# A change to a kernel

A Trainium2 kernel in raw Bass. Each change is traced through the code before it is run; then its result is given, and at the end why.

## The inputs

The reference program's inputs, by name, type and shape:

~~~text
x: float32 [3125, 256]
src: int32 [50000]
dst: int32 [50000]
edge_weight: float32 [50000]
L0_gnn_W_self: float32 [256, 256]
L0_gnn_W_neigh: float32 [256, 256]
L0_gnn_bias: float32 [256]
L0_ffn_ln_w: float32 [256]
L0_ffn_ln_b: float32 [256]
L0_ffn_W: float32 [256, 256]
L0_ffn_b: float32 [256]
~~~

## The kernel

This version passes the check below. Parts that the changes do not touch are left out, as marked.

~~~python
from contextlib import ExitStack
import concourse.bass as bass
from concourse import mybir
F32 = mybir.dt.float32
F16 = mybir.dt.float16
I32 = mybir.dt.int32
ALU = mybir.AluOpType
ACT = mybir.ActivationFunctionType
AX_X = mybir.AxisListType.X
def gnn_ffn_kernel(nc, x, src, dst, edge_weight, w_self, w_neigh, gnn_bias, ln_w, ln_b, w_ffn, b_ffn, out):
    N, C = x.shape
    E = src.shape[0]
    STEPS = 30
    LN_EPS = 1e-5
# ... lines 15 to 42 stand in the diff
        def sem(name):
# ... lines 44 to 59 stand in the diff
        rows_s = sb("rows_s", [128, 2, EG])
        src_i = sb("src_i", [128, 2, EG], I32)
        tab_cols = sb("tab_cols", [128, 4])
        tab_max = sb("tab_max", [128, 2])
        tab_int = sb("tab_int", [128, 2], I32)
        tab = sb("tab", [1, GROUPS, 2], I32)
        dstT = sb("dstT", [128, GROUPS + 1, 2])
        wT = sb("wT", [128, GROUPS + 1, 2])
        srcT = sb("srcT", [128, GROUPS * 2 + RING], I32)
        idx = sb("idx", [128, RING], I32)
        onehot = sb("onehot", [128, 2, 2, W])
# ... lines 71 to 77 stand in the diff
        wT_all = sb("wT_all", [128, 4, KC, C])
        w16 = sb("w16", [128, 2, KC, C], F16)
        rowsum = sb("rowsum", [128, 3, KC])
        rowmean = sb("rowmean", [128, 3, KC])
        lnw_bc = sb("lnw_bc", [128, C])
# ... lines 83 to 88 stand in the diff
        rstd = sb("rstd", [P, NT])
        ssq = sb("ssq", [P, NT])
        sd = sb("sd", [P, NT])
        var = sb("var", [P, NT])
        shift = sb("shift", [P, NT])
# ... lines 94 to 103 stand in the diff
        s_x = [sem(f"x_loaded_{g}") for g in range(NG)]
        s_par = sem("parameters_loaded")
        s_ident = sem("ident_made")
        s_cst = sem("constants_made")
        s_touch = sem("touch_made")
# ... lines 109 to 116 left out
        s_ln1w = sem("ln1_in_dram")
        s_wTt = sem("weights_transposed")
        s_wTe = sem("weights_evicted")
        s_fold = sem("weights_folded")
        s_bff = sem("ffn_bias_product")
# ... lines 122 to 125 left out
        s_selfe = sem("self_summed")
# ... lines 127 to 132 left out
        s_pad = sem("padding_made")
# ... lines 134 to 136 left out
        s_rw = sem("weight_sums_inverted")
# ... lines 138 to 141 left out
        s_np = sem("neigh_product")
        s_gsum = sem("gnn_row_summed")
        s_ss = sem("row_squares_summed")
        s_var = sem("x_variance_ready")
# ... lines 146 to 207 stand in the diff
            rest = table[RQ * EG:(GROUPS - 1) * EG].rearrange("(r k) -> r k", k=EG)
            eng.dma_start(tile[0:RQ - 1, 1, :], rest).then_inc(s, 16)
            tail = table[(GROUPS - 1) * EG:E].rearrange("(a k) -> a k", a=1)
            eng.dma_start(tile[RQ - 1:RQ, 1, 0:LAST], tail).then_inc(s, 16)
        def fill_edges(eng, table, tile, s):
            fill = table[E - (EG - LAST):E].rearrange("(a k) -> a k", a=1)
            eng.dma_start(tile[RQ - 1:RQ, 1, LAST:EG], fill).then_inc(s, 16)
# ... lines 215 to 221 stand in the diff
                sp.dma_start(w_raw[:, m, :, :], w.rearrange("(k p) c -> p k c", p=128)).then_inc(s_par, 16)
            sp.dma_start(lnw_bc[:], ln_w.rearrange("(a c) -> a c", a=1).broadcast_to([128, C])).then_inc(s_par, 16)
# ... lines 224 to 239 stand in the diff
            nc.gpsimd.memset(ident[:], 0.0).then_inc(s_pool, 1)
            pool.wait_ge(s_pool, 1)
            nc.gpsimd.affine_select(out=ident[:], in_=ident[:], compare_op=ALU.not_equal, fill=1.0, base=0,
                                    pattern=[[-1, 128]], channel_multiplier=1).then_inc(s_ident, 1)
            nc.gpsimd.memset(neighT[:, :, C:C + 1], 1.0 / (SHIFT * C)).then_inc(s_cst, 1)
            nc.gpsimd.iota(iota_f[:], pattern=[[1, SPAN]], base=0, channel_multiplier=0,
# ... lines 246 to 257 left out
            def layer_step(g):
                if g < NG:
                    pool.wait_ge(s_ss, (g + 1) * GT)
                    nc.gpsimd.tensor_scalar(ssq[:, rows_of(g)], ssq[:, rows_of(g)], EPS_NORM ** 2, None, ALU.max).then_inc(s_pool, 1)
                    pool.wait_ge(s_pool, g + 2)
                    nc.gpsimd.tensor_tensor(norm[:, rows_of(g)], ssq[:, rows_of(g)], mhalf[:, :], ALU.pow).then_inc(s_norm, 1)
                if 1 <= g <= NG:
# ... lines 265 to 291 stand in the diff
            fill_edges(act, src, src_i, s_src)
            act.wait_ge(s_dve, 1)
            load_edges(act, edge_weight, rows_w, s_wts)
            def deviation(g):
                act.wait_ge(s_var, g + 1)
                nc.scalar.activation(sd[:, rows_of(g)], var[:, rows_of(g)], ACT.Sqrt).then_inc(s_sd, 1)
            deviation(0)
            for g in range(NG - 1):
                deviation(g + 1)
                act.wait_ge(s_rec, 3 * g + 3)
                for t in range(g * GT, (g + 1) * GT):
                    nc.scalar.activation(work[:, t, :], x_sb[:, t, :], ACT.Identity, bias=shift[:, t:t + 1],
                                         scale=rstd[:, t:t + 1]).then_inc(s_ln1, 1)
# ... lines 305 to 320 left out
            def first_rows(g):
                act.wait_ge(s_shift, g + 1)
                for t in range(g * GT, (g + 1) * GT):
                    ins = nc.scalar.activation(y_sb[:, t, :], x_sb[:, t, :], ACT.Identity, bias=shift[:, t:t + 1],
                                               scale=rstd[:, t:t + 1])
                ins.then_inc(s_first, 1)
            def layer_step(g):
                if g < NG:
# ... lines 329 to 365 stand in the diff
            nc.vector.memset(wT[:, GROUPS, :], 0.0).then_inc(s_pad, 1)
            nc.vector.memset(tab_max[:], 0.0).then_inc(s_xnum, 1)
            def group_tables():
# ... lines 369 to 375 left out
                for q in range(2):
                    nc.vector.tensor_scalar(rows_d[0:RQ, q, :], rows_d[0:RQ, q, :], tab_cols[0:RQ, q:q + 1], None,
                                            ALU.subtract).then_inc(s_tabE, 1)
                dve.wait_ge(s_tabE, 6)
                nc.vector.tensor_scalar(small_i[0:RQ, 0, 0:2], tab_int[0:RQ, :], W_SHIFT, None,
                                        ALU.arith_shift_right).then_inc(s_tabE, 1)
                dve.wait_ge(s_tabE, 7)
# ... lines 383 to 389 stand in the diff
                for t in tiles:
                    nc.vector.bn_aggr(mv[:, t, :], st[:, t, :]).then_inc(s_stat0, 1)
                dve.wait_ge(s_stat0, (g + 1) * 2 * GT)
                nc.vector.tensor_scalar(var[:, rows_of(g)], mv[:, rows_of(g), 1], LN_EPS, None, ALU.add).then_inc(s_var, 1)
            def x_factors(g):
                rows = rows_of(g)
# ... lines 396 to 424 left out
            nc.vector.tensor_copy(dstT[:, 0:GROUPS, :].rearrange("p g h -> p h g"),
                                  psA[:, 1, 0:per].rearrange("p (h g) -> p h g", h=2)).then_inc(s_tabE, 1)
            dve.wait_ge(s_tabT, 2)
            nc.vector.tensor_copy(tab[:, :, :].rearrange("p g a -> p a g"), psB[0:1, 0, 0:2 * GROUPS].rearrange("p (a g) -> p a g", a=2)).then_inc(s_tabE, 1)
            dve.wait_ge(s_tabT, 3)
# ... lines 430 to 436 stand in the diff
            dve.wait_ge(s_fold, KC + 1)
            nc.vector.tensor_reduce(rowsum[:, 2, :], w_fold[:, :, :], AX_X, ALU.add).then_inc(s_fold, 1)
            dve.wait_ge(s_fold, KC + 2)
            nc.vector.tensor_scalar(rowmean[:, :, :], rowsum[:, :, :], 1.0 / C, None, ALU.mult).then_inc(s_fold, 1)
            dve.wait_ge(s_fold, KC + 3)
            for m in range(2):
                for k in range(KC):
# ... lines 444 to 450 stand in the diff
            dve.wait_ge(s_wTe, 4)
# ... lines 452 to 462 stand in the diff
            entry = [dve.alloc_register(f"vector_entry_{n}") for n in range(2 * RG)]
            dve.reg_mov(extra, 0)
            def make_onehot(o, g, k, s):
                for h in range(2):
                    nc.vector.tensor_scalar(o[:, h, :], iota_f[:, 0:W] if k is None else iota_f[:, bass.ds(k * W, W)],
                                            dstT[:, bass.ds(g, 1), h], wT[:, bass.ds(g, 1), h],
                                            ALU.is_equal, ALU.mult).then_inc(s, 1)
            def add_window(at, slot, s):
                cols = numT[:, :, bass.ds(at, W)]
                nc.vector.tensor_tensor(cols, cols, psB[:, slot, 0:KC * W].rearrange("p (c w) -> p c w", w=W),
                                        ALU.add).then_inc(s, 1)
            def self_sum(t, u):
# ... lines 475 to 481 stand in the diff
                with dve.Fori(first, end) as i:
                    dve.load(entry, tab[0:1, bass.ds(i * RG, RG), :].rearrange("a g b -> a (g b)"))
                    for j in range(RG):
                        g = i * RG + j
# ... lines 486 to 502 left out
                        if j % 2:
                            a = (j // 2) * SEG
                            nc.vector.tensor_copy(idx[:, a:a + SEG],
                                                  srcT[:, bass.ds((i + 1) * RING + a, SEG)]).then_inc(s_idx, 1)
                        if j in SUM_AT[0:tiles]:
                            self_sum(i * 2 + SUM_AT.index(j), SUM_AT.index(j))
# ... lines 509 to 524 stand in the diff
                    nc.vector.scalar_tensor_tensor(out=x_sb[:, t, :], in0=y_sb[:, t, :], scalar=norm[:, t:t + 1],
                                                   in1=x_sb[:, t, :], op0=ALU.mult, op1=ALU.add).then_inc(s_sum, 1)
                for t in range(g * GT, (g + 1) * GT):
                    dve.wait_ge(s_sum, 3 * g * GT + t % GT + 1)
                    nc.vector.bn_stats(st[:, t, :], x_sb[:, t, :]).then_inc(s_sum, 1)
                for t in range(g * GT, (g + 1) * GT):
                    dve.wait_ge(s_sum, (3 * g + 1) * GT + t % GT + 1)
# ... lines 532 to 535 left out
            def first_shift(g):
                dve.wait_ge(s_rstd1, g + 1)
                nc.vector.scalar_tensor_tensor(out=shift[:, rows_of(g)], in0=mv[:, rows_of(g), 0], scalar=-1.0,
                                               in1=rstd[:, rows_of(g)], op0=ALU.mult, op1=ALU.mult).then_inc(s_shift, 1)
            dve.wait_ge(s_selfe, NT + 2)
            def layer_step(g):
                if g < NG:
                    weight_sums(g)
                    layer_sum(g)
                if g >= LEAD:
# ... lines 546 to 616 stand in the diff
                return nc.tensor.transpose(o, i, ident[0:n, 0:n])
            pe.wait_ge(s_ident, 1)
            def transpose_table(o, table):
                for h in range(2):
                    for q in range(2):
                        at = h * GROUPS + q * RQ
                        mm = transpose(o[:, at:at + RQ], table[0:RQ, q, h * 128:(h + 1) * 128], RQ)
                return mm
            pe.wait_ge(s_idxE, 2)
            transpose_table(psA[:, 0, :], rows_s).then_inc(s_idxT, 1)
            pe.wait_ge(s_tabE, 8)
            transpose_table(psA[:, 1, :], rows_d).then_inc(s_tabT, 1)
            for c in range(4):
                mm = transpose(psB[0:1, 0, c * RQ:(c + 1) * RQ], tab_cols[0:RQ, c:c + 1], RQ)
# ... lines 631 to 637 stand in the diff
                if m >= 2:
                    pe.wait_ge(s_wTe, m - 1)
                for ki in range(KC):
                    for ko in range(KC):
                        w = w_raw[:, m, ko, ki * 128:(ki + 1) * 128] if m < 3 else w_fold[:, ko, ki * 128:(ki + 1) * 128]
                        mm = transpose(psB[:, m % 2, ki * C + ko * 128:ki * C + (ko + 1) * 128], w, 128)
                mm.then_inc(s_wTt, 1)
            pe.wait_ge(s_wTe, 4)
# ... lines 646 to 652 stand in the diff
            pe.reg_mov(extra, 0)
            def window(j, s):
                for c in range(KC):
                    for h in range(2):
                        rows = gath[:, 2 * j + h, c * 128:(c + 1) * 128]
                        mm = nc.tensor.matmul(psB[:, j % 2, c * W:(c + 1) * W], rows, onehot[:, j % 2, h, :],
                                              start=(h == 0), stop=(h == 1))
                mm.then_inc(s, 1)
            def self_transposes(t, u):
                pe.wait_ge(s_row, t + 1)
                for k in range(KC):
                    mm = transpose(psA[:, u, k * P:(k + 1) * P], row_slot[:, u, k * 128:(k + 1) * 128], P)
                mm.then_inc(s_xT, 1)
            def self_product(t, u):
                pe.wait_ge(s_xTe, t + 1)
                pe.wait_ge(s_selfe, t + 1)
                for k in range(KC):
                    mm = nc.tensor.matmul(psB[0:P, 2 + u, 0:C], lnT[:, u, k, :], wT_all[:, 0, k, :],
# ... lines 671 to 673 left out
            for first, end, tiles in RUNS:
                with pe.Fori(first, end) as i:
                    pe.load(entry, tab[0:1, bass.ds(i * RG, RG), :].rearrange("a g b -> a (g b)"))
                    for j in range(RG):
# ... lines 678 to 683 left out
                        with pe.If(count > 1):
                            with pe.Fori(1, count) as k:
                                pe.wait_ge(s_xoh, pe.snap(extra, min_val=0, max_val=GROUPS * SPAN // W) * 2 + 2)
# ... lines 687 to 689 left out
                            self_transposes(i * 2 + TRANSPOSE_AT.index(j), TRANSPOSE_AT.index(j))
                        if j in PRODUCT_AT[0:tiles]:
# ... lines 692 to 734 stand in the diff
    import numpy as _np
    import concourse.bacc as _bacc
# ... lines 737 to 748 left out
~~~

## The check

Each version is built for the chip and then run in the instruction-level simulator with its race detector on. The run must end, and the outputs must be finite and agree with the reference within bounds. A version can fail by a data race, a semaphore race, a deadlock, NaN or inf, wrong values, a read of memory that it has not written, or a refusal by the build. The simulator fills memory that was never written with NaN and refuses most reads of bytes that still belong to an earlier tile.

## Change 1, to the kernel above

~~~diff
--- before.py
+++ after.py
@@ -15,28 +15,31 @@
     EPS_WSUM = 1e-8
     EPS_NORM = 1e-12
     Y_SCALE = 100.0
-    P = 125
-    NT = N // P
-    PT = 128
+    P = 112
+    NT = -(-N // P)
     KC = C // 128
-    GT = 5
+    GT = 4
     NG = NT // GT
+    B = GT * P
+    FULL = (NT - 1) * P
+    TAIL = N - FULL
+    TAIL_A = 96
     W = 64
     W_SHIFT = 6
     EG = 256
     RQ = 98
     GROUPS = 2 * RQ
     LAST = E - (GROUPS - 1) * EG
-    SPAN = NT * PT
+    SPAN = 3200
     SHIFT = 0.25
     RING = 28
     RG = RING // 2
     SEG = 4
     SEGS = RING // SEG
     BODIES = GROUPS // RG
-    assert GT == 5 and SPAN >= N + W and N == NT * P and NT == NG * GT and C == 256 and 0 < LAST <= EG and E >= EG
-    assert NT * KC * P <= RING * C and GROUPS % RG == 0 and RING % SEG == 0 and 1 << W_SHIFT == W
-    ln1_dram = nc.dram_tensor("ln1_scratch", [N, C], F32, kind="Internal").ap()
+    assert GT == 4 and NG == 7 and SPAN >= N + W and SPAN >= NT * P and NT == NG * GT and C == 256 and 0 < LAST <= EG
+    assert GROUPS % RG == 0 and RING % SEG == 0 and 1 << W_SHIFT == W and TAIL_A < TAIL <= P and NT == 2 * BODIES
+    ln1_dram = nc.dram_tensor("ln1_scratch", [NT * P, C], F32, kind="Internal").ap()
     with ExitStack() as ctx:
         def sb(name, shape, dt=F32):
             return ctx.enter_context(nc.sbuf_tensor(name, shape, dt))
@@ -44,16 +47,22 @@
             return ctx.enter_context(nc.semaphore(name))
         x_sb = sb("x_sb", [P, NT, C])
         y_sb = sb("y_sb", [P, NT, C])
-        work = sb("work", [P, NT, C])
+        work_all = sb("work", [128, NT, C])
+        work = work_all[0:P, :, :]
         gath = sb("gath", [128, RING, C])
-        hT = gath[:, :, :].rearrange("p r c -> p (r c)").bitcast(F16)[:, 0:NT * KC * 2 * PT].rearrange(
-            "p (t k s n) -> p t k s n", t=NT, k=KC, s=2)[:, :, :, :, 0:P]
         row_slot = sb("row_slot", [P, 2, C])
         lnT = sb("lnT", [128, 2, KC, P])
         numT = sb("numT", [128, KC, SPAN])
-        h16 = numT[0:P, :, :].rearrange("p a c -> p (a c)").bitcast(F16)[:, 0:NT * 2 * C].rearrange(
-            "p (s t c) -> p s t c", t=NT, s=2)
         iota_f = sb("iota_f", [128, SPAN])
+        gath_flat = gath[:, :, :].rearrange("p r c -> p (r c)")
+        uT = gath_flat[:, 0:2 * KC * B].rearrange("p (r k n) -> p r k n", r=2, k=KC)
+        sqT = gath_flat[:, 2 * KC * B:4 * KC * B].rearrange("p (r k n) -> p r k n", r=2, k=KC)
+        loT = gath_flat[:, 4 * KC * B:RING * C].bitcast(F16)[:, 0:NG * KC * B].rearrange(
+            "p (g k n) -> p g k n", g=NG, k=KC)
+        hiT = iota_f[:, :].bitcast(F16)[:, 0:NG * KC * B].rearrange("p (g k n) -> p g k n", g=NG, k=KC)
+        sT = numT[:, :, :].rearrange("p k n -> p (k n)")[:, 0:NG * KC * B].rearrange("p (g k n) -> p g k n", g=NG, k=KC)
+        hnT = work_all[:, :, :].rearrange("p t c -> p (t c)")[:, 0:NG * KC * B].rearrange(
+            "p (g k n) -> p g k n", g=NG, k=KC)
         small_i = sb("small_i", [128, 2, EG], I32)
         rows_w = sb("rows_w", [128, 2, EG])
         rows_d = sb("rows_d", [128, 2, EG])
@@ -71,7 +80,7 @@
         touch = sb("touch", [128, 1])
         touched = sb("touched", [128, 1])
         ident = sb("ident", [128, 128])
-        ident16 = sb("ident16", [128, 128], F16)
+        ones_c = sb("ones_c", [128, 2, 32])
         neighT = sb("neighT", [128, KC, C + 1])
         w_raw = sb("w_raw", [128, 3, KC, C])
         w_fold = sb("w_fold", [128, KC, C])
@@ -83,6 +92,14 @@
         bias_bc = sb("bias_bc", [P, C])
         bff_bc = sb("bff_bc", [P, C])
         lnb_col = sb("lnb_col", [128, KC])
+        bff_col = sb("bff_col", [128, KC])
+        bcol = sb("bcol", [128, KC])
+        b100 = sb("b100", [128, KC])
+        zero_col = sb("zero_col", [128, 1])
+        sums = sb("sums", [128, 2, P])
+        mean2 = sb("mean2", [P, 2, GT])
+        vstep = sb("vstep", [P, 2, GT])
+        rstep = sb("rstep", [P, 2, GT])
         lnb_mat = sb("lnb_mat", [128, KC, P])
         st = sb("st", [P, NT, 6])
         mv = sb("mv", [P, NT, 2])
@@ -94,10 +111,15 @@
         norm = sb("norm", [P, NT])
         wsum = sb("wsum", [P, NT])
         mhalf = sb("mhalf", [P, GT])
-        var_step = sb("var_step", [P, NG, 4, GT])
-        ZB = 5
-        psA = ctx.enter_context(nc.psum_tensor("psA", [128, 3, 512], F32))
-        psB = ctx.enter_context(nc.psum_tensor("psB", [128, ZB, 512], F32))
+        ZB = 4
+        ps = ctx.enter_context(nc.psum_tensor("ps", [128, 8, 512], F32))
+        psA = ps[:, 0:3, :]
+        psB = ps[:, 3:8, :]
+        psN = ps[:, 4:8, :]
+        psZ = ps[:, 0:4, :]
+        psF = ps[:, 4:6, :]
+        psS = ps[:, 6, 0:P]
+        psV = ps[0:P, 7, 0:128]
         s_dst = sem("dst_loaded")
         s_src = sem("src_loaded")
         s_wts = sem("edge_weights_loaded")
@@ -146,62 +168,66 @@
         s_sd = sem("deviation_ready")
         s_rec = sem("x_rstd_ready")
         s_first = sem("first_rows_ready")
-        s_y = sem("rows_ready")
-        s_tanh = sem("tanh_ready")
-        s_u = [sem(f"u_ready_{g}") for g in range(NG)]
+        s_w16 = sem("split_weights_ready")
+        s_xb = sem("bias_added_to_residual")
+        s_z = [sem(f"z_chunk_{c}_ready") for c in range(KC)]
+        s_tanh = [sem(f"tanh_chunk_{c}_ready") for c in range(KC)]
+        s_u = [sem(f"u_chunk_{c}_ready") for c in range(KC)]
         s_silu = sem("silu_ready")
-        s_w16 = sem("split_weights_ready")
-        s_hi = [sem(f"high_part_ready_{g}") for g in range(NG)]
+        s_sq = sem("squares_ready")
+        s_sum2 = sem("column_sums_ready")
+        s_sume = sem("column_sums_evicted")
+        s_sumT = sem("column_sums_transposed")
+        s_m2 = sem("squared_means_ready")
+        s_v = sem("variances_ready")
+        s_rs = sem("rstd_ready")
+        s_fac = sem("factors_spread")
+        s_hn = sem("normalized_ready")
+        s_hi = sem("high_part_ready")
         s_lo = sem("low_part_ready")
-        s_bn = sem("stats_ready")
-        s_rstd = sem("rstd_ready")
-        s_dev = sem("variance_chain")
-        s_vare = sem("variance_ready")
         s_pool = sem("pool_chain")
-        s_hT = sem("h_transposed")
-        s_hTe = sem("hT_evicted")
-        s_z = sem("ffn_product")
+        s_zr = sem("last_product_rows")
         s_res = sem("result_ready")
         s_out = sem("out_written")
         block = ctx.enter_context(nc.Block())
-        x_dram = x.rearrange("(t p) c -> p t c", p=P)
-        ln1_out = ln1_dram.rearrange("(t p) c -> p t c", p=P)
-        out_dram = out.rearrange("(t p) c -> p t c", p=P)
-        psT = psA[:, :, :].rearrange("p b c -> p (b c)").bitcast(F16).rearrange("p (m n) -> p m n", n=PT)
-        PAIRS = [(0, 2), (2, 4), (4, 5)]
-        NP = len(PAIRS)
-        HI_ON_ACT = (0, 2, 4)
-        U_ON_POOL = (2, 4)
-        K_END = STEPS * NG
+        K_LAST = STEPS * NG
+        K_END = K_LAST + NG
+        UNROLL = 2 * NG
         FOLDED = KC + 3 + 4 * KC
         LEAD = 2
-        LAG = 4
         def rows_of(g):
             return slice(g * GT, (g + 1) * GT)
-        def z_bank(g, n):
-            return (g * NP + n) % ZB
-        def before(k, g, d, start, end):
-            if end and g - d >= 0:
-                return None
-            if start and g - d < 0:
-                return None
-            return k - d, (g - d) % NG
-        def ffn_slots(eng, slot, layer_step=None):
+        def move_rows(eng, dram, tile, g, s, store):
+            def move(d, t):
+                if store:
+                    eng.dma_start(d, t).then_inc(s, 16)
+                else:
+                    eng.dma_start(t, d).then_inc(s, 16)
+            full = dram[0:FULL, :].rearrange("(t p) c -> p t c", p=P)
+            if g < NG - 1:
+                move(full[:, rows_of(g), :], tile[:, rows_of(g), :])
+            else:
+                move(full[:, g * GT:NT - 1, :], tile[:, g * GT:NT - 1, :])
+                move(dram[FULL:FULL + TAIL_A, :], tile[0:TAIL_A, NT - 1, :])
+                move(dram[FULL + TAIL_A:N, :], tile[TAIL_A:TAIL, NT - 1, :])
+        def ffn_slots(slot, eng, layer_step=None):
             if layer_step:
-                for i in range(LEAD):
+                for i in range(NG + LEAD):
                     layer_step(i)
-            for g in range(NG):
-                if layer_step:
-                    layer_step(g + LEAD)
-                slot(g, g, True, False)
-            with eng.Fori(1, STEPS) as it:
-                for g in range(NG):
-                    slot(it * NG + g, g, False, False)
-            for g in range(LAG):
-                slot(K_END + g, g, False, True)
-        RUNS = [(0, NT // 2, 2), (NT // 2, NT // 2 + 1, 1), (NT // 2 + 1, BODIES, 0)]
+            for q in range(NG):
+                slot(q, q)
+            with eng.Fori(0, (STEPS - 2) // 2) as it:
+                for i in range(NG, NG + UNROLL):
+                    slot(it * UNROLL + i, i)
+            for q in range(K_LAST - NG, K_END):
+                slot(q, q)
+        def lagged(q, d):
+            return not isinstance(q, int) or 0 <= q - d < K_LAST
+        def wait_block(eng, s, q, d):
+            if not isinstance(q, int) or q - d >= 0:
+                eng.wait_ge(s, q - d + 1 if isinstance(q, int) else q + (1 - d))
+        RUNS = [(0, BODIES, 2)]
         TRANSPOSE_AT, PRODUCT_AT, SUM_AT = (2, 9), (4, 11), (5, 12)
-        assert NT % 2 == 1 and BODIES > NT // 2 + 1
         def load_edges(eng, table, tile, s):
             full = table[0:RQ * EG].rearrange("(r k) -> r k", k=EG)
             eng.dma_start(tile[0:RQ, 0, :], full).then_inc(s, 16)
@@ -215,7 +241,9 @@
         @block.sync
         def _(sp):
             for g in range(NG):
-                sp.dma_start(x_sb[:, g * GT:(g + 1) * GT, :], x_dram[:, g * GT:(g + 1) * GT, :]).then_inc(s_x[g], 16)
+                if g == NG - 1:
+                    sp.wait_ge(s_touch, 2)
+                move_rows(sp, x, x_sb, g, s_x[g], False)
             load_edges(sp, dst, small_i, s_dst)
             fill_edges(sp, dst, small_i, s_dst)
             for m, w in enumerate((w_self, w_neigh, w_ffn)):
@@ -224,16 +252,18 @@
             sp.dma_start(bias_bc[:], gnn_bias.rearrange("(a c) -> a c", a=1).broadcast_to([P, C])).then_inc(s_par, 16)
             sp.dma_start(bff_bc[:], b_ffn.rearrange("(a c) -> a c", a=1).broadcast_to([P, C])).then_inc(s_par, 16)
             sp.dma_start(lnb_col[:], ln_b.rearrange("(k p) -> p k", p=128), allow_slow_non_contiguous=True).then_inc(s_par, 16)
+            sp.dma_start(bff_col[:], b_ffn.rearrange("(k p) -> p k", p=128), allow_slow_non_contiguous=True).then_inc(s_par, 16)
+            ln1_out = ln1_dram.rearrange("(t p) c -> p t c", p=P)
             for g in range(NG):
                 if g < NG - 1:
                     sp.wait_ge(s_ln1, (g + 1) * GT)
                 else:
                     sp.wait_ge(s_ln1v, GT)
-                sp.dma_start(ln1_out[:, g * GT:(g + 1) * GT, :], work[:, g * GT:(g + 1) * GT, :]).then_inc(s_ln1w, 16)
+                sp.dma_start(ln1_out[:, rows_of(g), :], work[:, rows_of(g), :]).then_inc(s_ln1w, 16)
             for g in range(NG):
-                sp.wait_ge(s_res, g + 1)
-                sp.dma_start(out_dram[:, g * GT:(g + 1) * GT, :], y_sb[:, g * GT:(g + 1) * GT, :]).then_inc(s_out, 16)
-            sp.wait_ge(s_out, 16 * NG)
+                sp.wait_ge(s_res, 2 * g + 2)
+                move_rows(sp, out, x_sb, g, s_out, True)
+            sp.wait_ge(s_out, 16 * (NG + 2))
             sp.wait_ge(s_ln1w, 16 * NG)
         @block.gpsimd
         def _(pool):
@@ -265,27 +295,27 @@
                     n = g - 1
                     pool.wait_ge(s_var, NG + n + 1)
                     nc.gpsimd.tensor_tensor(rstd[:, rows_of(n)], var[:, rows_of(n)], mhalf[:, :], ALU.pow).then_inc(s_rstd1, 1)
-            def low_part(k, g):
-                pool.wait_ge(s_hi[g], k + (NG - g))
-                nc.gpsimd.tensor_tensor(h16[:, 1, rows_of(g), :], work[:, rows_of(g), :], h16[:, 0, rows_of(g), :],
-                                        ALU.subtract).then_inc(s_lo, 1)
-            def sum_u(k, g):
-                if g in U_ON_POOL:
-                    pool.wait_ge(s_tanh, k + 1)
-                    nc.gpsimd.tensor_tensor(work[:, rows_of(g), :], work[:, rows_of(g), :], y_sb[:, rows_of(g), :],
-                                            ALU.add).then_inc(s_u[g], NG)
-            def rstd_of(k, g):
-                pool.wait_ge(s_vare, k + 1)
-                nc.gpsimd.tensor_tensor(rstd[:, rows_of(g)], var_step[:, g, 3, :], mhalf[:, :], ALU.pow).then_inc(s_rstd, 1)
-            def slot(k, g, start, end):
-                if not end:
-                    sum_u(k, g)
-                if b := before(k, g, 3, start, end):
-                    rstd_of(*b)
-                if b := before(k, g, 1, start, end):
-                    low_part(*b)
+            def bias_residual(g):
+                pool.wait_ge(s_first, g + 1)
+                nc.gpsimd.tensor_tensor(x_sb[:, rows_of(g), :], x_sb[:, rows_of(g), :],
+                                        bff_bc[:, :].unsqueeze(1).broadcast_to([P, GT, C]), ALU.add).then_inc(s_xb, 1)
+            def rstd_of(q, b, r):
+                wait_block(pool, s_v, q, b)
+                wait_block(pool, s_fac, q, b + 2)
+                nc.gpsimd.tensor_tensor(rstep[:, r, :], vstep[:, r, :], mhalf[:, :], ALU.pow).then_inc(s_rs, 1)
+            def low_part(q, b, g):
+                wait_block(pool, s_hn, q, b)
+                wait_block(pool, s_hi, q, b)
+                nc.gpsimd.tensor_tensor(loT[:, g, :, :], hnT[:, g, :, :], hiT[:, g, :, :], ALU.subtract).then_inc(s_lo, 1)
+            def slot(q, i):
+                if isinstance(q, int) and q < NG:
+                    bias_residual(q)
+                if lagged(q, 2):
+                    rstd_of(q, 2, (i - 2) % 2)
+                if lagged(q, 4):
+                    low_part(q, 4, (i - 4) % NG)
             pool.wait_ge(s_cst, 3)
-            ffn_slots(pool, slot, layer_step)
+            ffn_slots(slot, pool, layer_step)
         @block.scalar
         def _(act):
             load_edges(act, src, src_i, s_src)
@@ -329,37 +359,53 @@
                     squares(g)
                 if g >= LEAD:
                     first_rows(g - LEAD)
-            def evict(k, g):
-                act.wait_ge(s_hT, k + 1)
-                nc.scalar.copy(hT[:, rows_of(g), :, :, :].rearrange("p j k s n -> p (j k s) n"),
-                               psT[:, 0:GT * KC * 2, 0:P]).then_inc(s_hTe, 1)
-            def tanh_rows(k, g, start):
-                if start:
-                    act.wait_ge(s_first, g + 1)
-                else:
-                    act.wait_ge(s_y, (k - NG) * NP + (NP + ZB))
-                nc.scalar.activation(work[:, rows_of(g), :], y_sb[:, rows_of(g), :], ACT.Tanh, scale=1.0 / Y_SCALE).then_inc(s_tanh, 1)
-            def silu_rows(k, g):
-                act.wait_ge(s_u[g], k + (NG - g))
-                nc.scalar.activation(work[:, rows_of(g), :], work[:, rows_of(g), :], ACT.Silu, scale=1.0 / Y_SCALE).then_inc(s_silu, 1)
-            def high_part(k, g):
-                if g in HI_ON_ACT:
-                    act.wait_ge(s_silu, k + 1)
-                    act.wait_ge(s_np, NT)
-                    nc.scalar.copy(h16[:, 0, rows_of(g), :], work[:, rows_of(g), :]).then_inc(s_hi[g], NG)
-            def slot(k, g, start, end):
-                if not end:
-                    tanh_rows(k, g, start)
-                if b := before(k, g, 3, start, end):
-                    evict(*b)
-                if b := before(k, g, 1, start, end):
-                    silu_rows(*b)
-                if b := before(k, g, 1, start, end):
-                    high_part(*b)
-            ffn_slots(act, slot, layer_step)
+            def tanh_chunk(q, i, c):
+                wait_block(act, s_z[c], q, 0)
+                first = isinstance(q, int) and q < NG
+                nc.scalar.activation(uT[:, i % 2, c, :], psZ[:, (i % 2) * KC + c, 0:B], ACT.Tanh,
+                                     bias=zero_col[:, 0:1] if first else bcol[:, c:c + 1],
+                                     scale=1.0 / Y_SCALE).then_inc(s_tanh[c], 1)
+            def silu_rows(q, i):
+                for c in range(KC):
+                    wait_block(act, s_u[c], q, 0)
+                wait_block(act, s_hi, q, NG)
+                nc.scalar.activation(sT[:, i % NG, :, :], uT[:, i % 2, :, :], ACT.Silu, scale=1.0 / Y_SCALE).then_inc(s_silu, 1)
+            def square_rows(q, i):
+                wait_block(act, s_silu, q, 0)
+                wait_block(act, s_sum2, q, 2)
+                nc.scalar.activation(sqT[:, i % 2, :, :], sT[:, i % NG, :, :], ACT.Square).then_inc(s_sq, 1)
+            def evict_sums(q, b, r):
+                wait_block(act, s_sum2, q, b)
+                wait_block(act, s_sumT, q, b + 2)
+                nc.scalar.copy(sums[:, r, :], psS).then_inc(s_sume, 1)
+            def square_means(q, b, r):
+                wait_block(act, s_sumT, q, b)
+                wait_block(act, s_v, q, b + 2)
+                nc.scalar.activation(mean2[:, r, :], psV.rearrange("p (j m) -> p j m", j=GT)[:, :, 0],
+                                     ACT.Square).then_inc(s_m2, 1)
+            def slot(q, i):
+                live = lagged(q, 0)
+                if live:
+                    tanh_chunk(q, i, 0)
+                    tanh_chunk(q, i, 1)
+                if lagged(q, 2):
+                    square_means(q, 2, (i - 2) % 2)
+                if live:
+                    silu_rows(q, i)
+                if lagged(q, 1):
+                    evict_sums(q, 1, (i - 1) % 2)
+                if live:
+                    square_rows(q, i)
+            ffn_slots(slot, act, layer_step)
         @block.vector
         def _(dve):
             nc.vector.memset(touch[:], 0.0).then_inc(s_touch, 1)
+            nc.vector.memset(x_sb[:, NT - 1, :], 0.0).then_inc(s_touch, 1)
+            nc.vector.memset(zero_col[:], 0.0).then_inc(s_pad, 1)
+            nc.vector.memset(ones_c[:], 0.0).then_inc(s_pad, 1)
+            dve.wait_ge(s_pad, 2)
+            nc.vector.memset(ones_c[:, 0, 0:16], 1.0 / C).then_inc(s_pad, 1)
+            nc.vector.memset(ones_c[:, 1, 16:32], 1.0 / C).then_inc(s_pad, 1)
             nc.vector.memset(rows_w[:], 0.0).then_inc(s_dve, 1)
             nc.vector.memset(srcT[:], 0).then_inc(s_idxE, 1)
             nc.vector.memset(dstT[:, GROUPS, :], 0.0).then_inc(s_pad, 1)
@@ -383,7 +429,7 @@
                 nc.vector.tensor_scalar(tab_cols[0:RQ, 2:4], small_i[0:RQ, 0, 0:2], 1.0, None, ALU.add).then_inc(s_tabE, 1)
             def x_stats(g):
                 tiles = range(g * GT, (g + 1) * GT)
-                dve.wait_ge(s_x[g], 16)
+                dve.wait_ge(s_x[g], 16 if g < NG - 1 else 48)
                 for t in tiles:
                     nc.vector.bn_stats(st[:, t, :], x_sb[:, t, :]).then_inc(s_stat0, 1)
                 dve.wait_ge(s_stat0, g * 2 * GT + GT)
@@ -430,7 +476,7 @@
             nc.vector.tensor_copy(wT[:, 0:GROUPS, :].rearrange("p g h -> p h g"),
                                   psB[:, 1, 0:per].rearrange("p (h g) -> p h g", h=2)).then_inc(s_tabE, 1)
             dve.wait_ge(s_tabE, 11)
-            dve.wait_ge(s_par, 7 * 16)
+            dve.wait_ge(s_par, 8 * 16)
             for k in range(KC):
                 nc.vector.tensor_tensor(w_fold[:, k, :], w_raw[:, 2, k, :], lnw_bc[:, :], ALU.mult).then_inc(s_fold, 1)
             nc.vector.tensor_reduce(rowsum[:, 0:2, :], w_raw[:, 0:2, :, :], AX_X, ALU.add).then_inc(s_fold, 1)
@@ -444,7 +490,7 @@
                     nc.vector.tensor_scalar(w_raw[:, m, k, :], w_raw[:, m, k, :], rowmean[:, m, k:k + 1], None,
                                             ALU.subtract).then_inc(s_fold, 1)
             for k in range(KC):
-                nc.vector.tensor_scalar(w_fold[:, k, :], w_fold[:, k, :], rowmean[:, 2, k:k + 1], Y_SCALE * float(C) ** 0.5,
+                nc.vector.tensor_scalar(w_fold[:, k, :], w_fold[:, k, :], rowmean[:, 2, k:k + 1], Y_SCALE,
                                         ALU.subtract, ALU.mult).then_inc(s_fold, 1)
             for k in range(KC):
                 nc.vector.tensor_copy(lnb_mat[:, k, :], lnb_col[:, k:k + 1].broadcast_to([128, P])).then_inc(s_fold, 1)
@@ -452,11 +498,12 @@
             nc.vector.tensor_copy(w16[:, 0, :, :], wT_all[:, 3, :, :]).then_inc(s_w16, 1)
             dve.wait_ge(s_w16, 1)
             nc.vector.tensor_tensor(w16[:, 1, :, :], wT_all[:, 3, :, :], w16[:, 0, :, :], ALU.subtract).then_inc(s_w16, 1)
-            nc.vector.tensor_copy(ident16[:, :], ident[:, :]).then_inc(s_w16, 1)
             dve.wait_ge(s_bff, 1)
             nc.vector.tensor_tensor(bff_bc[:, :], bff_bc[:, :], psB[0:P, 0, 0:C], ALU.add).then_inc(s_fold, 1)
-            dve.wait_ge(s_fold, FOLDED + 1)
-            nc.vector.tensor_scalar(bff_bc[:, :], bff_bc[:, :], Y_SCALE, None, ALU.mult).then_inc(s_fold, 1)
+            dve.wait_ge(s_bff, 2)
+            nc.vector.tensor_tensor(bcol[:, :], bff_col[:, :], psB[:, 1, 0:KC], ALU.add).then_inc(s_fold, 1)
+            dve.wait_ge(s_fold, FOLDED + 2)
+            nc.vector.tensor_scalar(b100[:, :], bcol[:, :], Y_SCALE, None, ALU.mult).then_inc(s_fold, 1)
             dve.sem_inc(s_selfe, 2)
             extra = dve.alloc_register("vector_extra_windows")
             column = dve.alloc_register("window_column")
@@ -475,7 +522,7 @@
                 dve.wait_ge(s_self, t + 1)
                 nc.vector.tensor_tensor(y_sb[:, bass.ds(t, 1), :].rearrange("p a c -> p (a c)"), psB[0:P, 2 + u, 0:C],
                                         bias_bc[:, :], ALU.add).then_inc(s_selfe, 1)
-            dve.wait_ge(s_pad, 2)
+            dve.wait_ge(s_pad, 6)
             dve.wait_ge(s_cst, 3)
             make_onehot(onehot[:, 0, :, :], 0, None, s_oh)
             for first, end, tiles in RUNS:
@@ -509,16 +556,14 @@
             def weight_sums(g):
                 rows = rows_of(g)
                 dve.wait_ge(s_np, (g + 1) * GT)
-                nc.vector.tensor_scalar(wsum[:, rows], psB[0:P, :, C], EPS_WSUM, None, ALU.max).then_inc(s_rw, 1)
+                nc.vector.tensor_scalar(wsum[:, rows], psN[0:P, :, C], EPS_WSUM, None, ALU.max).then_inc(s_rw, 1)
                 dve.wait_ge(s_rw, 2 * g + 1)
                 nc.vector.reciprocal(wsum[:, rows], wsum[:, rows]).then_inc(s_rw, 1)
                 dve.wait_ge(s_rw, 2 * g + 2)
             def layer_sum(g):
                 for t in range(g * GT, (g + 1) * GT):
-                    nc.vector.scalar_tensor_tensor(out=y_sb[:, t, :], in0=psB[0:P, t % ZB, 0:C], scalar=wsum[:, t:t + 1],
+                    nc.vector.scalar_tensor_tensor(out=y_sb[:, t, :], in0=psN[0:P, t % ZB, 0:C], scalar=wsum[:, t:t + 1],
                                                    in1=y_sb[:, t, :], op0=ALU.mult, op1=ALU.add).then_inc(s_gsum, 1)
-                if g == NG - 1:
-                    dve.sem_inc(s_y, ZB)
             def residual(g):
                 dve.wait_ge(s_norm, g + 1)
                 for t in range(g * GT, (g + 1) * GT):
@@ -546,71 +591,47 @@
                     first_shift(g - LEAD)
                 if 1 <= g <= NG:
                     residual(g - 1)
-            def sum_u(k, g):
-                if g not in U_ON_POOL:
-                    dve.wait_ge(s_tanh, k + 1)
-                    nc.vector.tensor_tensor(work[:, rows_of(g), :], work[:, rows_of(g), :], y_sb[:, rows_of(g), :],
-                                            ALU.add).then_inc(s_u[g], NG)
-            def high_part(k, g):
-                if g in HI_ON_ACT:
-                    return
-                dve.wait_ge(s_silu, k + 1)
-                dve.wait_ge(s_np, NT)
-                nc.vector.tensor_copy(h16[:, 0, rows_of(g), :], work[:, rows_of(g), :]).then_inc(s_hi[g], NG)
-            def stats(k, g):
-                dve.wait_ge(s_silu, k + 1)
-                for t in range(g * GT, (g + 1) * GT):
-                    nc.vector.bn_stats(st[:, t, :], work[:, t, :]).then_inc(s_bn, 1)
-            def differences(k, g):
-                sg = st[:, rows_of(g), :]
-                dve.wait_ge(s_bn, k * GT + GT)
-                nc.vector.tensor_tensor(var_step[:, g, 0, :], sg[:, :, 1], sg[:, :, 4], ALU.subtract).then_inc(s_dev, 1)
-                nc.vector.scalar_tensor_tensor(out=var_step[:, g, 1, :], in0=sg[:, :, 2], scalar=C * LN_EPS, in1=sg[:, :, 5],
-                                               op0=ALU.add, op1=ALU.add).then_inc(s_dev, 1)
-            def square(k, g):
-                dve.wait_ge(s_dev, k * 3 + 1)
-                nc.vector.scalar_tensor_tensor(out=var_step[:, g, 2, :], in0=var_step[:, g, 0, :], scalar=C / 4.0, in1=var_step[:, g, 0, :],
-                                               op0=ALU.mult, op1=ALU.mult).then_inc(s_dev, 1)
-            def variance(k, g):
-                dve.wait_ge(s_dev, k * 3 + 3)
-                nc.vector.tensor_tensor(var_step[:, g, 3, :], var_step[:, g, 2, :], var_step[:, g, 1, :], ALU.add).then_inc(s_vare, 1)
-            def next_rows(k, g, n):
-                a, b = PAIRS[n]
-                dve.wait_ge(s_z, k * NP + (n + 1))
-                for j in range(a, b):
-                    ins = nc.vector.scalar_tensor_tensor(
-                        out=y_sb[:, g * GT + j, :], in0=psB[0:P, z_bank(g, n), (j - a) * C:(j - a + 1) * C],
-                        scalar=rstd[:, g * GT + j:g * GT + j + 1], in1=bff_bc[:, :], op0=ALU.mult, op1=ALU.add)
-                ins.then_inc(s_y, 1)
-            def result(g):
-                dve.wait_ge(s_y, (K_END - NG + g + 1) * NP + ZB)
-                nc.vector.scalar_tensor_tensor(out=y_sb[:, rows_of(g), :], in0=y_sb[:, rows_of(g), :], scalar=1.0 / Y_SCALE,
-                                               in1=x_sb[:, rows_of(g), :], op0=ALU.mult, op1=ALU.add).then_inc(s_res, 1)
-            def slot(k, g, start, end):
-                if end:
-                    result(g)
-                b2, b3 = before(k, g, 3, start, end), before(k, g, LAG, start, end)
-                if b2:
-                    differences(*b2)
-                if b3:
-                    dve.wait_ge(s_rstd, b3[0] + 1)
-                    next_rows(*b3, 0)
-                if b2:
-                    square(*b2)
-                if b3:
-                    next_rows(*b3, 1)
-                if b2:
-                    variance(*b2)
-                if b3:
-                    next_rows(*b3, 2)
-                if b := before(k, g, 2, start, end):
-                    stats(*b)
-                if not end:
-                    sum_u(k, g)
-                if b := before(k, g, 1, start, end):
-                    high_part(*b)
-            ffn_slots(dve, slot, layer_step)
-            result(NG - 1)
+            def sum_u(q, i, c):
+                wait_block(dve, s_tanh[c], q, 0)
+                first = isinstance(q, int) and q < NG
+                nc.vector.scalar_tensor_tensor(out=uT[:, i % 2, c, :], in0=psZ[:, (i % 2) * KC + c, 0:B],
+                                               scalar=zero_col[:, 0:1] if first else b100[:, c:c + 1],
+                                               in1=uT[:, i % 2, c, :], op0=ALU.add, op1=ALU.add).then_inc(s_u[c], 1)
+            def factors(r):
+                return psF[:, r, 0:B].unsqueeze(1).broadcast_to([128, KC, B])
+            def normalize(q, b, r, g):
+                wait_block(dve, s_fac, q, b)
+                nc.vector.tensor_tensor(hnT[:, g, :, :], sT[:, g, :, :], factors(r), ALU.mult).then_inc(s_hn, 1)
+            def high_part(q, b, r, g):
+                nc.vector.tensor_tensor(hiT[:, g, :, :], sT[:, g, :, :], factors(r), ALU.mult).then_inc(s_hi, 1)
+            def variance(q, b, r):
+                wait_block(dve, s_m2, q, b)
+                wait_block(dve, s_rs, q, b + 2)
+                nc.vector.scalar_tensor_tensor(out=vstep[:, r, :],
+                                               in0=psV.rearrange("p (j m) -> p j m", j=GT)[:, :, 16],
+                                               scalar=LN_EPS, in1=mean2[:, r, :], op0=ALU.add, op1=ALU.subtract).then_inc(s_v, 1)
+            def result(g, n):
+                dve.wait_ge(s_zr, g * 2 + n + 1)
+                rows = x_sb[:, g * GT + 2 * n:g * GT + 2 * n + 2, :].rearrange("p t c -> p (t c)")
+                nc.vector.scalar_tensor_tensor(out=rows, in0=psZ[0:P, ((g + K_LAST) % 2) * 2 + n, :], scalar=1.0 / Y_SCALE,
+                                               in1=rows, op0=ALU.mult, op1=ALU.add).then_inc(s_res, 1)
+            def slot(q, i):
+                live = lagged(q, 0)
+                if live:
+                    sum_u(q, i, 0)
+                else:
+                    result(q - K_LAST, 0)
+                if lagged(q, 4):
+                    normalize(q, 4, (i - 4) % 2, (i - 4) % NG)
+                if live:
+                    sum_u(q, i, 1)
+                else:
+                    result(q - K_LAST, 1)
+                if lagged(q, 4):
+                    high_part(q, 4, (i - 4) % 2, (i - 4) % NG)
+                if lagged(q, 2):
+                    variance(q, 2, (i - 2) % 2)
+            ffn_slots(slot, dve, layer_step)
         @block.tensor
         def _(pe):
             def transpose(o, i, n):
@@ -631,7 +652,7 @@
             mm.then_inc(s_tabT, 1)
             pe.wait_ge(s_wts, 48)
             transpose_table(psB[:, 1, :], rows_w).then_inc(s_tabT, 1)
-            pe.wait_ge(s_par, 7 * 16)
+            pe.wait_ge(s_par, 8 * 16)
             pe.wait_ge(s_tabE, 11)
             pe.wait_ge(s_fold, FOLDED)
             for m in range(4):
@@ -646,7 +667,12 @@
             for k in range(KC):
                 mm = nc.tensor.matmul(psB[0:P, 0, 0:C], lnb_mat[:, k, :], wT_all[:, 2, k, :], start=(k == 0), stop=(k == KC - 1))
             mm.then_inc(s_bff, 1)
-            pe.wait_ge(s_fold, FOLDED + 1)
+            for d in range(KC):
+                for k in range(KC):
+                    mm = nc.tensor.matmul(psB[:, 1, d:d + 1], wT_all[:, 2, k, d * 128:(d + 1) * 128], lnb_col[:, k:k + 1],
+                                          start=(k == 0), stop=(k == KC - 1))
+            mm.then_inc(s_bff, 1)
+            pe.wait_ge(s_fold, FOLDED + 2)
             pe.wait_ge(s_cst, 3)
             extra = pe.alloc_register("tensor_extra_windows")
             entry = [pe.alloc_register(f"tensor_entry_{n}") for n in range(2 * RG)]
@@ -692,43 +718,86 @@
                             self_product(i * 2 + PRODUCT_AT.index(j), PRODUCT_AT.index(j))
             pe.wait_ge(s_num, GROUPS + 1)
             pe.wait_ge(s_xnum, pe.snap(extra, min_val=0, max_val=GROUPS * SPAN // W) + 1)
+            pe.wait_ge(s_selfe, NT + 2)
             for t in range(NT):
                 if t >= ZB:
                     pe.wait_ge(s_gsum, t - ZB + 1)
                 for k in range(KC):
-                    mm = nc.tensor.matmul(psB[0:P, t % ZB, 0:C + 1], numT[:, k, t * P:(t + 1) * P], neighT[:, k, :],
+                    mm = nc.tensor.matmul(psN[0:P, t % ZB, 0:C + 1], numT[:, k, t * P:(t + 1) * P], neighT[:, k, :],
                                           start=(k == 0), stop=(k == KC - 1))
                 mm.then_inc(s_np, 1)
             pe.wait_ge(s_gsum, NT)
-            def transposes(k, g):
-                pe.wait_ge(s_lo, k + 1)
+            TERMS = [(c, wp, part) for part, wp in ((0, 0), (0, 1), (1, 0)) for c in range(KC)]
+            def first_chunk(q, i, d):
+                if q >= 2:
+                    pe.wait_ge(s_u[d], q - 1)
+                if d == 0:
+                    pe.wait_ge(s_first, q + 1)
                 for j in range(GT):
-                    for c in range(KC):
-                        for part in range(2):
-                            mm = nc.tensor.transpose(psT[:, (j * KC + c) * 2 + part, 0:P],
-                                                     h16[:, part, g * GT + j, c * 128:(c + 1) * 128],
-                                                     ident16[0:P, 0:P])
-                mm.then_inc(s_hT, 1)
-            def products(k, g):
-                pe.wait_ge(s_hTe, k + 1)
-                for n, (a, b) in enumerate(PAIRS):
-                    pe.wait_ge(s_y, k * NP + (n + 1))
-                    for j in range(a, b):
-                        terms = [(c, hp, wp) for c in range(KC) for hp, wp in ((0, 0), (0, 1), (1, 0))]
-                        for c, hp, wp in terms:
-                            mm = nc.tensor.matmul(psB[0:P, z_bank(g, n), (j - a) * C:(j - a + 1) * C],
-                                                  hT[:, g * GT + j, c, hp, :], w16[:, wp, c, :],
-                                                  start=((c, hp, wp) == terms[0]), stop=((c, hp, wp) == terms[-1]))
-                    mm.then_inc(s_z, 1)
-            def slot(k, g, start, end):
-                if b := before(k, g, 4, start, end):
-                    products(*b)
-                if b := before(k, g, 2, start, end):
-                    if c := before(k, g, 3, start, end):
-                        pe.wait_ge(s_hTe, c[0] + 1)
-                    transposes(*b)
-            pe.wait_ge(s_w16, 3)
-            ffn_slots(pe, slot)
+                    mm = transpose(psZ[:, (i % 2) * KC + d, j * P:(j + 1) * P], y_sb[:, q * GT + j, d * 128:(d + 1) * 128], P)
+                mm.then_inc(s_z[d], 1)
+            def chunk(q, i, d):
+                wait_block(pe, s_u[d], q, 2)
+                g = i % NG
+                if d == 0:
+                    wait_block(pe, s_hi, q, NG)
+                    wait_block(pe, s_lo, q, NG)
+                for n, (c, wp, part) in enumerate(TERMS):
+                    mm = nc.tensor.matmul(psZ[:, (i % 2) * KC + d, 0:B], w16[:, wp, c, d * 128:(d + 1) * 128],
+                                          (loT if part else hiT)[:, g, c, :], start=(n == 0), stop=(n == len(TERMS) - 1))
+                mm.then_inc(s_z[d], 1)
+            def last_rows(q, n):
+                g = q - K_LAST
+                if q - 2 < K_LAST:
+                    pe.wait_ge(s_u[n], q - 1)
+                else:
+                    pe.wait_ge(s_res, (g - 2) * 2 + n + 1)
+                if n == 0:
+                    pe.wait_ge(s_hi, q - NG + 1)
+                    pe.wait_ge(s_lo, q - NG + 1)
+                for j in (2 * n, 2 * n + 1):
+                    for m, (c, wp, part) in enumerate(TERMS):
+                        mm = nc.tensor.matmul(psZ[0:P, ((g + K_LAST) % 2) * 2 + n, (j % 2) * C:(j % 2 + 1) * C],
+                                              (loT if part else hiT)[:, g, c, j * P:(j + 1) * P], w16[:, wp, c, :],
+                                              start=(m == 0), stop=(m == len(TERMS) - 1))
+                mm.then_inc(s_zr, 1)
+            def column_sums(q, b, r, g):
+                wait_block(pe, s_sq, q, b)
+                wait_block(pe, s_sume, q, b + 1)
+                parts = [(src, row, c) for src, row in ((sT[:, g, :, :], 0), (sqT[:, r, :, :], 1)) for c in range(KC)]
+                for n, (src, row, c) in enumerate(parts):
+                    for j in range(GT):
+                        mm = nc.tensor.matmul(psS[32 * j:32 * j + 32, :], ones_c[:, row, :], src[:, c, j * P:(j + 1) * P],
+                                              start=(n == 0), stop=(n == len(parts) - 1), tile_position=(0, 32 * j))
+                mm.then_inc(s_sum2, 1)
+            def sums_to_rows(q, b, r):
+                wait_block(pe, s_sume, q, b)
+                wait_block(pe, s_v, q, b + 1)
+                transpose(psV, sums[:, r, :], 128).then_inc(s_sumT, 1)
+            def spread_factors(q, b, r):
+                wait_block(pe, s_rs, q, b)
+                wait_block(pe, s_hi, q, b + 2)
+                for j in range(GT):
+                    mm = transpose(psF[:, r, j * P:(j + 1) * P], rstep[:, r, j:j + 1].broadcast_to([P, 128]), P)
+                mm.then_inc(s_fac, 1)
+            def main(q, i, d):
+                if isinstance(q, int) and q < NG:
+                    first_chunk(q, i, d)
+                elif isinstance(q, int) and q >= K_LAST:
+                    last_rows(q, d)
+                else:
+                    chunk(q, i, d)
+            def slot(q, i):
+                main(q, i, 0)
+                if lagged(q, 2):
+                    sums_to_rows(q, 2, (i - 2) % 2)
+                main(q, i, 1)
+                if lagged(q, 1):
+                    column_sums(q, 1, (i - 1) % 2, (i - 1) % NG)
+                if lagged(q, 3):
+                    spread_factors(q, 3, (i - 3) % 2)
+            pe.wait_ge(s_w16, 2)
+            ffn_slots(slot, pe)
 _INS = ['x', 'src', 'dst', 'edge_weight', 'L0_gnn_W_self', 'L0_gnn_W_neigh', 'L0_gnn_bias', 'L0_ffn_ln_w',
         'L0_ffn_ln_b', 'L0_ffn_W', 'L0_ffn_b']
 def kernel(**inputs):
~~~

### Trace

**Step 1. Inventory.**
- Constants: P=112, GT=4, B, FULL, TAIL. SPAN is 3200, RUNS is one range, ln1 scratch is padded.
- Buffers: `work` is a 112-partition view. uT, sqT and loT lie over `gath`, hiT over `iota_f`, sT over `numT`, hnT over `work_all`. New small columns are added.
- PSUM: one `ps`; psA banks 0-2, psB 3-7, psN 4-7, psZ 0-3, psF 4-5, psS 6, psV 7.
- Semaphores and `ffn_slots`: per-chunk s_z, s_tanh, s_u; 14 slots per loop trip.
- SP: tail moves, a b_ffn column load, output from x_sb.
- Pool: residual bias, rstd, low part. ACT: tanh, silu, square, evictions. DVE: memsets, bias columns, sum, normalise, variance, result. PE: bias column product, transposed FFN, column sums, factor spreading.

**Step 2. Shapes.** The old assert `N == NT * P` with P=125, SPAN=NT*128 and the new 3200 agree at N=3125. Then NT=28, NG=7, B=448, FULL=3024, TAIL=101. GROUPS=196, so BODIES=14 and `NT == 2 * BODIES` holds. Tile 27 of numT ends at 3136, below 3200. The self loop covers t=0 to 27 with two tiles per body.

**Step 3. Do the aliases fit?** NG*KC*B=6272. hiT takes 12544 of 12800 bytes. loT starts at float 3584 and has 7168 halves. sT has 6400 floats, hnT 7168. uT ends at 1792 and sqT at 3584. No views overlap. SBUF: the four large buffers take 112 KiB and printed totals come to roughly 198 KiB, against about 208 usable.

**Step 4. Tail rows: are partitions 101-111 of tile 27 unwritten?** DVE memsets `x_sb[:, NT - 1, :]` with s_touch reaching 2, and SP waits `s_touch, 2` before group 6. That group has three DMAs, and `x_stats` waits 48. Output issues 6+3 DMAs, matching `16 * (NG + 2)`. Zero rows give variance zero plus LN_EPS, and the neighbour denominator is clamped, so they stay finite.

**Step 5. Setup counts.** s_par has three weights, lnw, bias, bff, lnb and bff_col: eight, and both printed waits say `8 * 16`. s_pad gets two memsets, two partial memsets and two table pads: six. The partial memsets wait for 2, which closes the WAW. s_fold reaches FOLDED=13, then 14 (bff_bc) and 15 (bcol); PE waits FOLDED+2 before windows reuse banks 3 and 4. `b100` waits for the same value. The column product goes to bank 4 after `s_wTe, 4`; its second `start` clears bits, not the finished first column.

**Step 6. Neighbour phase.** Can psN collide with self products in banks 5 and 6? The added `pe.wait_ge(s_selfe, NT + 2)` follows the last self sum. Tile 4 writes bank 4 after s_gsum is 1, which follows `weight_sums(0)` on DVE. Before the FFN, `s_gsum, NT` releases banks 4-7. Banks 0-3 were emptied before s_selfe and s_num reached their totals.

**Step 7. Loop numbering.** Slots 0-6 are static; trips 0-13 give q=7 to 202; the tail is 203-216. UNROLL=14 keeps q%2 and q%7 equal to those of i. At q=7 the largest distance, 7, waits for 1. A nonnegative static distance waits for q-d+1.

**Step 8. Main banks, q=0, 100, 209.** PE writes bank `(i % 2) * KC + d` after s_u of block q-2. ACT waits s_z at q+1, DVE waits s_tanh at q+1. Thus ACT read, DVE read and next PE write of one bank form a chain. uT is reused at q+2 after silu q on the same ACT queue, which the Trainium skill's ScalarE and PSUM pages describe as strict FIFO; the order itself comes from ACT's own `wait_block(act, s_silu, q, 0)` in `square_rows`, which stands between them. Silu waits for both s_u.

**Step 9. Statistics.** column_sums(q-1) waits for squares, and for eviction of q-2 before reusing bank 6. Four 32-column tiles write separate quadrants, each with `start` at n=0; the Trainium skill's PSUM page makes the cleared zone bank by quadrant, so they do not clear each other. Columns 0-15 hold the mean and 16-31 the mean square. The transpose gives [112,128], read at 32j and 32j+16. PE reuses bank 7 only after s_v of the former block; DVE reads it after s_m2, so ACT and DVE do not read together. Variance is (mean square + eps) - mean squared.

**Step 10. Factors.** Pool reuses rstep after s_fac two blocks back. spread_factors waits s_rs, and s_hi two blocks back, so DVE has left that psF bank. The broadcast transpose puts row p's rstd in column p of all partitions. Normalize waits s_fac; high_part follows on DVE.

**Step 11. Ring reuse.** Can silu overwrite sT still in use? It waits s_hi of q-7, after normalise, high part and column sums. Can hiT, loT or hnT be overwritten too early? Slot q writes block q-4 over q-11. PE consumed q-11 at q-4 after s_lo; DVE at slot q has already depended on s_z(q). Pool waits s_hi(q-4), inheriting that order.

**Step 12. Cycle search.** PE slot q waits for ACT results of q-1, s_v(q-3), s_rs(q-3) and s_hi(q-5): all previous slots. ACT slot q needs PE slot q, while DVE's variance comes after both sums that silu needs. No back edge. Layer steps now all precede slot 0 on Pool, ACT and DVE; PE has no layer step there and its slots need only s_first from them.

**Step 13. Tail.** At q=210 PE waits s_u 209 (block 208), at 211 value 210, then s_res of two groups back. s_zr values 2g+n+1 match two increments per block. Hi of block 209 comes at DVE slot 213, before last_rows at 216.

**Step 14. s_xb is never waited for: does result race with the bias addition?** Each `bias_residual` waits s_first. Pool's q=6 slot precedes later rstd work, whose s_rs leads through s_fac, s_hi and s_zr to result. Each Q7 core proceeds in its own order, and a later instruction's completion covers all eight cores. This closes it.

**Step 15. Arithmetic.** Z is 100 times the product; tanh uses z/100+bcol, the sum adds b100, and the first block uses zero bias because y already holds it. Removing sqrt(C) matches the unscaled variance. The final z/100 plus x plus unscaled bff_bc agrees. Fp16 hi and lo terms are kept.

**Step 16. Gather prefetch.** loT now reaches ring slot 26, where the old view ended at slot 24. The loop's final gather waits are left out, so the printed lines do not settle whether padded gathers drain.

**Step 17. Weighing.** No printed fault was found. The riskiest access is hiT and loT reuse across the seven-block ring, closed by PE's `wait_block(pe, s_lo, q, NG)` and the s_z to s_tanh chain. The forecast is a pass, with the unseen gather drain as residue.

Verdict before the run: it passes the check (chance of passing: 77 in 100).

### Result

The version passed the check. It also gave the right result on a Trainium2 chip.

## Why change 1 passed

A near version failed with a data race:

~~~text
PsumBankConflict: PSUM bank conflict (core 0): PE WRITE(ps) and the earlier Activation READ(ps) both use PSUM bank 6, partitions 0-31, and nothing orders them: the earlier instruction is Activation instruction #166 and engine PE is only synchronized with Activation instructions through #163.
Prior Instruction I-671 : ACT TensorCopy wait:S[column_sums_ready]>=1 out=[dt.float32@sums_set:[[224, 128], [1, 112]]] in=[dt.float32@ps_set+3072:[[4096, 128], [1, 112]]]  update:S[column_sums_evicted]++1
[cut]
~~~

From that version to this one (the hunks that bear on the fault; 8 others are left out):

~~~diff
--- before.py
+++ after.py
@@ -119,6 +119,6 @@
         psZ = ps[:, 0:4, :]
         psF = ps[:, 4:6, :]
-        psS = ps[:, 6, :].rearrange("p (r n) -> p r n", r=2)
-        psV = ps[:, 7, :].rearrange("p (r n) -> p r n", r=2)
+        psS = ps[:, 6, 0:P]
+        psV = ps[0:P, 7, 0:128]
         s_dst = sem("dst_loaded")
         s_src = sem("src_loaded")
@@ -378,9 +378,9 @@
                 wait_block(act, s_sum2, q, b)
                 wait_block(act, s_sumT, q, b + 2)
-                nc.scalar.copy(sums[:, r, :], psS[:, r, 0:P]).then_inc(s_sume, 1)
+                nc.scalar.copy(sums[:, r, :], psS).then_inc(s_sume, 1)
             def square_means(q, b, r):
                 wait_block(act, s_sumT, q, b)
                 wait_block(act, s_v, q, b + 2)
-                nc.scalar.activation(mean2[:, r, :], psV[0:P, r, 0:32 * GT].rearrange("p (j m) -> p j m", j=GT)[:, :, 0],
+                nc.scalar.activation(mean2[:, r, :], psV.rearrange("p (j m) -> p j m", j=GT)[:, :, 0],
                                      ACT.Square).then_inc(s_m2, 1)
             def slot(q, i):
@@ -763,15 +764,15 @@
             def column_sums(q, b, r, g):
                 wait_block(pe, s_sq, q, b)
-                wait_block(pe, s_sume, q, b + 2)
+                wait_block(pe, s_sume, q, b + 1)
                 parts = [(src, row, c) for src, row in ((sT[:, g, :, :], 0), (sqT[:, r, :, :], 1)) for c in range(KC)]
                 for n, (src, row, c) in enumerate(parts):
                     for j in range(GT):
-                        mm = nc.tensor.matmul(psS[32 * j:32 * j + 32, r, 0:P], ones_c[:, row, :], src[:, c, j * P:(j + 1) * P],
+                        mm = nc.tensor.matmul(psS[32 * j:32 * j + 32, :], ones_c[:, row, :], src[:, c, j * P:(j + 1) * P],
                                               start=(n == 0), stop=(n == len(parts) - 1), tile_position=(0, 32 * j))
                 mm.then_inc(s_sum2, 1)
             def sums_to_rows(q, b, r):
                 wait_block(pe, s_sume, q, b)
-                wait_block(pe, s_v, q, b + 2)
-                transpose(psV[0:P, r, 0:128], sums[:, r, :], 128).then_inc(s_sumT, 1)
+                wait_block(pe, s_v, q, b + 1)
+                transpose(psV, sums[:, r, :], 128).then_inc(s_sumT, 1)
             def spread_factors(q, b, r):
                 wait_block(pe, s_rs, q, b)
~~~

The statistics path reuses one PSUM bank per stage. `psS = ps[:, 6, 0:P]` is written by PE in `column_sums` and read by ACT in `evict_sums`, block after block. What keeps them apart is PE's wait for `s_sume`, made in `sums_to_rows` earlier in the slot and again as `wait_block(pe, s_sume, q, b + 1)`: with b=1, slot q writes block q-1 only after block q-2 has been copied out.

The near version cut bank 6 into two halves, `rearrange("p (r n) -> p r n", r=2)`, and waited with `b + 2`, as if two halves were two buffers. Block 1 could then be written while block 0 was still being read. The message shows this: PE writes bank 6, partitions 0-31, and nothing orders it against the ACT copy with `column_sums_ready]>=1`, the copy of block 0. Disjoint columns give no safety. The deciding rule, which the message applies to bank 6 and the Trainium skill's PSUM page states, is that two engines may not access one bank and quadrant together, whatever the columns.

Bank 7 has the same shape. `wait_block(pe, s_v, q, b + 1)` waits for the DVE read of the previous block, which itself follows ACT's through `s_m2`; the near version had `b + 2` there too. That it would also have conflicted is likely, not run. The psZ and psF buffers occupy separate banks, so distance 2 is sound for them.

The trace in hindsight. The forecast was right. Step 9 decided it: it notes the wait "for eviction of q-2 before reusing bank 6" and that bank 7 is reused "only after s_v of the former block", the two orders the near version lacked. No order or count in the trace is found false, but two supporting remarks are. Step 8 credits the strict FIFO to the ScalarE page as well; only the PSUM page of the two says it. Step 15 is right that the first block takes a zero bias, but not because `y_sb` already holds the FFN bias: `first_rows` adds only `shift`, and the first block has had no FFN product to bias. Step 6 rests partly on left-out window and count lines for banks 0-3 being empty. Step 16 left open whether gathers drain before the views over `gath` are written; the checker's pass settles it for the simulator, and the chip run gave the right result. Step 17 named the `hiT` and `loT` ring as riskiest; the near run shows the single-bank statistics were the more fragile place.

To carry over. When a PSUM buffer is double-buffered for two engines, check that the two copies lie in different banks or quadrants; if they are halves of one bank in the same quadrants, and each block's read waits only for that block's write, as here, PE's write must be ordered after the read of the immediately preceding block, not only after the one before it.
